# A change to a kernel

A Trainium2 kernel in raw Bass. Each change is traced through the code before it is run; then its result is given, and at the end why.

## The inputs

From the reference program:

~~~python
kernel_name = 'mk_rec_standalone_d1_rec_r8_f6c60e'
_drawn_inputs = setup_inputs
def setup_inputs(seed: int=0):
    np.random.seed(seed)
    _w = jnp.asarray
    def _rec_inputs():
        import jax
        import jax.numpy as jnp
        _rk = jax.random.key(seed)
        r_x = -0.000520686 + 1.00062 * jax.random.normal(jax.random.fold_in(_rk, 1), (512, 32, 32), jnp.float32)
        return r_x
    r_x = _rec_inputs()
    def _L0_rec_setup():
        import jax, jax.numpy as jnp
        import numpy as np
        def _cin(x, Ws, bs):
            B, F, D = x.shape
            h = x
            directs = []
            n_layers = len(Ws)
            for i, (W, b) in enumerate(zip(Ws, bs)):
                O = W.shape[0]
                H = h.shape[1]
                z = jnp.einsum('bhd,bmd,ohm->bod', h, x, W.reshape(O, H, F))
                z = jax.nn.relu(z + b[None, :, None])
                if i < n_layers - 1:
                    half = O // 2
                    h, direct = (z[:, :half, :], z[:, half:, :])
                else:
                    direct = z
                directs.append(direct)
            out = jnp.concatenate(directs, axis=1)
            return jnp.sum(out, axis=-1)
        key = jax.random.key(seed)
        ks = jax.random.split(key, 4)
        B, F, D = (256, 32, 32)
        x = jax.random.normal(ks[0], (B, F, D), dtype=jnp.float32)
        W0 = jax.random.normal(ks[1], (128, 32 * F), dtype=jnp.float32) * 0.05
        W1 = jax.random.normal(ks[2], (128, 64 * F), dtype=jnp.float32) * 0.05
        W2 = jax.random.normal(ks[3], (1, 64 * F), dtype=jnp.float32) * 0.05
        return {'x': x, 'W0': W0, 'b0': jnp.zeros((128,), jnp.float32), 'W1': W1, 'b1': jnp.zeros((128,), jnp.float32), 'W2': W2, 'b2': jnp.zeros((1,), jnp.float32)}
    _L0_rec_all = _L0_rec_setup()
    _L0_rec_in = {k: v for k, v in _L0_rec_all.items() if k in ('W0', 'b0', 'W1', 'b1', 'W2', 'b2')}
    del _L0_rec_all
    return {'r_x': r_x, 'L0_rec_W0': _L0_rec_in['W0'], 'L0_rec_b0': _L0_rec_in['b0'], 'L0_rec_W1': _L0_rec_in['W1'], 'L0_rec_b1': _L0_rec_in['b1'], 'L0_rec_W2': _L0_rec_in['W2'], 'L0_rec_b2': _L0_rec_in['b2']}
def setup_inputs(seed=0):
    import zlib
    import numpy as np
    out = dict(_drawn_inputs(seed))
    spreads = {'L0_rec_b0': (0.0, 0.1), 'L0_rec_b1': (0.0, 0.1)}
    factors = {}
    for name, (base, spread) in spreads.items():
        noise = np.random.default_rng([zlib.crc32(name.encode()), seed]).standard_normal(out[name].shape)
        drawn = base * np.exp(spread * noise) if base else spread * noise
        out[name] = jnp.asarray(drawn.astype(out[name].dtype))
    for name, factor in factors.items():
        out[name] = (out[name] * factor).astype(out[name].dtype)
    return out
~~~

## The kernel

This version passes the check below. Lines that stand in the diff are not repeated here, as marked.

~~~python
from contextlib import ExitStack
import concourse.bass as bass
from concourse import mybir
F32 = mybir.dt.float32
F32R = mybir.dt.float32r
BF16 = mybir.dt.bfloat16
ALU = mybir.AluOpType
ACT = mybir.ActivationFunctionType
AX_X = mybir.AxisListType.X
P = 128
FIELDS = 32
D = 32
CHUNK = 512
PAIR = 2 * CHUNK
HALF = 64
T0 = 5
T1 = 16
SLOTS = T0 + T1
SYM_ROWS = 16 * FIELDS + FIELDS // 2
PARTS = 3
RING = 7
XE_RING = 3
AHEAD = 4
# ... lines 24 to 30 stand in the diff
    def __init__(self, i, k, last=False):
        first = T0 if last else 0
        self.k, self.i = k, i
        self.layer1 = k >= T0
        self.pair = i if self.layer1 else i + 1
        self.tile = k - T0 if self.layer1 else k
        self.before = T0 + SLOTS * i + (k - first)
        self.done = self.before + 1
        place = T0 + k - first if not last else T0 + SLOTS * i + k - first
# ... lines 40 to 45 stand in the diff
    def __init__(self, k):
        self.k, self.layer1, self.pair, self.tile = k, False, 0, k
        self.before, self.done = k, k + 1
# ... lines 49 to 61 stand in the diff
            return ctx.enter_context(nc.sbuf_tensor(name, shape, dt))
        def psum(name, shape):
            return ctx.enter_context(nc.psum_tensor(name, shape, F32))
        def sem(name):
            return ctx.enter_context(nc.semaphore(name))
        w0a = sb("w0a", [P, T0, P])
        w0b = sb("w0b", [P, T0, P])
        w1s = sb("w1s", [P, T1, P])
        w0_hi = sb("w0_hi", [P, T0, P], F32R)
        w0_lo = sb("w0_lo", [P, T0, P], F32R)
        w1_hi = sb("w1_hi", [P, T1, P], F32R)
        w1_lo = sb("w1_lo", [P, T1, P], F32R)
        w2s = sb("w2s", [HALF, FIELDS])
        b0s = sb("b0s", [P, 1])
        b1s = sb("b1s", [P, 1])
# ... lines 77 to 90 stand in the diff
        h1 = sb("h1", [P, PAIR])
# ... lines 92 to 105 stand in the diff
        small_loaded = sem("small_loaded")
        final_loaded = sem("final_loaded")
# ... lines 108 to 123 stand in the diff
        lo_vector_ready = sem("lo_vector_ready")
        lo_pool_ready = sem("lo_pool_ready")
        slot_done = sem("slot_done")
        h1_ready = sem("h1_ready")
        direct0_ready = sem("direct0_ready")
        direct1_ready = sem("direct1_ready")
        h2_ready = sem("h2_ready")
        direct_summed = sem("direct_summed")
        u_ready = sem("u_ready")
        v_ready = sem("v_ready")
        z2_summed = sem("z2_summed")
        z2_ready = sem("z2_ready")
        turned = sem("turned")
        z2_final = sem("z2_final")
# ... lines 138 to 224 stand in the diff
        @block.tensor
# ... lines 226 to 232 stand in the diff
                xp = xp1 if slot.layer1 else xp0
                pe.matmul(xe[:, slot.xe[c], :], sels[:, slot.k, :], xp[:, c * CHUNK:(c + 1) * CHUNK],
                          start=True, stop=True).then_inc(xe_ready, 1)
            def contract(slot, c):
                acc = acc1 if slot.layer1 else acc0
                w_hi, w_lo, tiles = (w1_hi, w1_lo, T1) if slot.layer1 else (w0_hi, w0_lo, T0)
# ... lines 239 to 245 stand in the diff
                    pe.wait_ge(lo_vector_ready if slot.on_vector else lo_pool_ready, slot.lo)
# ... lines 247 to 265 stand in the diff
                after = [] if is_last else [Slot(i + 1, k, before_last) for k in range(T0 if before_last else 0, SLOTS)]
                ahead = slots[AHEAD:] + after[:AHEAD]
                for n, slot in enumerate(slots):
                    if slot.k == 0:
                        pe.wait_ge(h1_ready, 2 * (i + 1))
                        pe.wait_ge(direct0_ready, i + 1)
                    if slot.k == T0 and not is_first:
                        pe.wait_ge(direct1_ready, i)
                        pe.wait_ge(h2_ready, i)
# ... lines 275 to 296 stand in the diff
                    contract(slot, c)
            body(0, is_first=True)
            with pe.Fori(1, last - 1) as i:
# ... lines 300 to 308 stand in the diff
                if r >= 2:
                    pe.wait_ge(res_ready, 2 * (r - 1))
                for half in range(2):
                    rows = slice(half * HALF, (half + 1) * HALF)
                    start = half * B_PAIR + r
# ... lines 314 to 336 stand in the diff
                if not isinstance(slot.done, int) or slot.done > RING:
                    dve.wait_ge(slot_done, slot.done - RING)
                other = h1 if slot.layer1 else x4
                for c in range(2):
                    cols = slice(c * CHUNK, (c + 1) * CHUNK)
                    dve.wait_ge(xe_ready, 2 * slot.before + c + 1)
                    dve.tensor_tensor(prod[:, slot.ring, cols], xe[:, slot.xe[c], :], other[:, cols],
# ... lines 344 to 349 stand in the diff
                for n, slot in enumerate(slots):
                    multiply(slot)
                    if n >= LO_LAG and slots[n - LO_LAG].on_vector:
                        make_lo(slots[n - LO_LAG])
                    after(slot)
                for slot in slots[-LO_LAG:]:
                    if slot.on_vector:
                        make_lo(slot)
# ... lines 358 to 380 stand in the diff
                    dve.wait_ge(x4_loaded, 64 * (i + 2))
                slots_of([Slot(i, k, is_last) for k in range(T0 if is_last else 0, SLOTS)], after)
# ... lines 383 to 394 stand in the diff
                    dve.tensor_copy(res[:, r, half * HALF:(half + 1) * HALF], acc[:, r % 2, 0:HALF]).then_inc(res_ready, 1)
            dve.wait_ge(z2_final, 1)
            dve.tensor_copy(res[:, :, P:P + 1], xe[:, 2, 0:4].rearrange("p (r a) -> p r a", a=1)).then_inc(res_ready, 1)
        @block.gpsimd
        def _(pool):
            def slots_of(slots):
# ... lines 401 to 406 stand in the diff
            with pool.Fori(0, last) as i:
                slots_of([Slot(i, k) for k in range(SLOTS)])
# ... lines 409 to 428 stand in the diff
            def leave_layer0(i, done, is_first=False):
                act.wait_ge(slot_done, done)
                if not is_first:
                    act.wait_ge(prod_ready, 2 * (T0 + SLOTS * i))
                for half in range(2):
                    act.activation(h1[half * HALF:(half + 1) * HALF, :],
                                   acc0[0:HALF, :, :].rearrange("p c n -> p (c n)"), ACT.Relu,
                                   bias=b0s[0:HALF, :]).then_inc(h1_ready, 1)
                if not is_first:
                    act.wait_ge(direct_summed, i)
                act.activation(direct[0:HALF, :], acc0[HALF:P, :, :].rearrange("p c n -> p (c n)"), ACT.Relu,
                               bias=b0s[HALF:P, :]).then_inc(direct0_ready, 1)
            def leave_layer1(i, done):
                act.wait_ge(slot_done, done)
                act.wait_ge(direct_summed, i + 1)
                act.activation(h2[:, :], acc1[0:HALF, :, :].rearrange("p c n -> p (c n)"), ACT.Relu,
# ... lines 445 to 464 stand in the diff
            with act.Fori(1, last) as i:
# ... lines 466 to 472 stand in the diff
    import concourse.bacc as bacc
# ... lines 474 to 479 stand in the diff
    straight = np.ascontiguousarray(w0[:, a, b].T)
    mirrored = np.ascontiguousarray(w0[:, b[fields:], a[fields:]].T)
    w1 = np.asarray(L0_rec_W1).reshape(P, HALF, T1, 2).transpose(3, 1, 2, 0)
# ... lines 483 to 501 stand in the diff
           for n, v in arrays.items()}
    out = nc.dram_tensor("out_0", (samples, P + 1), F32, kind="ExternalOutput").ap()
    cin_kernel(nc, *ins.values(), out)
    r = run_bass_kernel_spmd(nc, [{f"in_{n}": v for n, v in arrays.items()}], core_ids=[0])
    return r.results[0]["out_0"]
~~~

## The check

Each version is built for the chip and then run in the instruction-level simulator with its race detector on. The run must end, and the outputs must be finite and agree with the reference within bounds. A version can fail by a data race, a semaphore race, a deadlock, NaN or inf, wrong values, a read of memory that it has not written, or a refusal by the build. The simulator fills memory that was never written with NaN and refuses most reads of bytes that still belong to an earlier tile.

## Change 1, to the kernel above

~~~diff
--- before.py
+++ after.py
@@ -24,7 +24,9 @@
 LO_ON_VECTOR = (2, 6, 8, 10, 12, 14, 16, 18)
 LO_LAG = 2
 B_PAIR = PAIR // D
-Z2_COLS = PAIR // P
+BLOCKS = PAIR // P
+Q = PAIR // 4
+STACKED = T0 - 1
 def count_lo(k, on_vector, first=0):
     return sum((s in LO_ON_VECTOR) == on_vector for s in range(first, k + 1))
 class Slot:
@@ -40,6 +42,7 @@
         self.ring = place % RING
         self.xe = [(2 * place + c) % XE_RING for c in range(2)]
         self.on_vector = k in LO_ON_VECTOR
+        self.stacked = k == STACKED
         self.lo = (count_lo(T0 - 1, self.on_vector) + count_lo(SLOTS - 1, self.on_vector) * i
                    + count_lo(k, self.on_vector, first))
 class FirstSlot(Slot):
@@ -49,13 +52,14 @@
         self.ring = k % RING
         self.xe = [(2 * k + c) % XE_RING for c in range(2)]
         self.on_vector = k in LO_ON_VECTOR
+        self.stacked = k == STACKED
         self.lo = count_lo(k, self.on_vector)
-def cin_kernel(nc, x, w0_straight, w0_mirrored, b0, w1, b1, w2, b2, sel, ident, pick_chunk, pick_b, out):
+def cin_kernel(nc, x, x_cols, w0_straight, w0_mirrored, b0, w1, b1, w2, b2, sel, ident, pick_b, out):
     n_cols = x.shape[1]
     pairs = n_cols // PAIR
     last = pairs - 1
     q_cols = n_cols // 4
-    early = PAIR
+    groups = [slice(0, Q), slice(Q, 4 * Q), slice(4 * Q, q_cols)]
     samples = n_cols // D
     with ExitStack() as ctx:
         def sb(name, shape, dt=F32):
@@ -77,14 +81,13 @@
         b2s = sb("b2s", [P, 1])
         sels = sb("sels", [PARTS * FIELDS, SLOTS, P], BF16)
         idents = sb("idents", [P, P])
-        pick_chunks = sb("pick_chunks", [HALF, 2])
         pick_bs = sb("pick_bs", [P, 4])
         xq = sb("xq", [P, q_cols])
         xq_parts = sb("xq_parts", [P, PARTS, q_cols], BF16)
         xp0 = sb("xp0", [PARTS * FIELDS, PAIR], BF16)
         xp1 = sb("xp1", [PARTS * FIELDS, PAIR], BF16)
         x4 = sb("x4", [P, PAIR])
-        xv = sb("xv", [HALF, CHUNK])
+        xt = sb("xt", [P, n_cols // P * FIELDS])
         prod = sb("prod", [P, RING, PAIR])
         hi = sb("hi", [P, RING, PAIR], F32R)
         lo = sb("lo", [P, RING, PAIR], F32R)
@@ -92,14 +95,15 @@
         h2 = sb("h2", [HALF, PAIR])
         direct = sb("direct", [P, PAIR])
         sums = sb("sums", [P, samples + B_PAIR])
-        v = sb("v", [HALF, CHUNK])
-        z2 = sb("z2", [P, Z2_COLS * pairs])
+        v = sb("v", [P, BLOCKS * FIELDS])
+        z2_in = sb("z2_in", [P, BLOCKS * pairs])
+        z2 = sb("z2", [P, BLOCKS * pairs])
         res = sb("res", [P, 4, P + 1])
         xe = psum("xe", [P, XE_RING, CHUNK])
         acc0 = psum("acc0", [P, 2, CHUNK])
         acc1 = psum("acc1", [P, 2, CHUNK])
         uz = psum("uz", [P, CHUNK])
-        parts_dram = nc.dram_tensor("parts_scratch", (PARTS, FIELDS, n_cols), BF16, kind="Internal").ap()
+        parts_dram = nc.dram_tensor("parts_scratch", (P, PARTS, q_cols), BF16, kind="Internal").ap()
         w0_zeroed = sem("w0_zeroed")
         w0_loaded = sem("w0_loaded")
         w1_loaded = sem("w1_loaded")
@@ -108,16 +112,14 @@
         w0_summed = sem("w0_summed")
         w_hi_ready = sem("w_hi_ready")
         w_lo_ready = sem("w_lo_ready")
-        xq_loaded = sem("xq_loaded")
-        xq_late_loaded = sem("xq_late_loaded")
+        xq_loaded = [sem(f"xq_loaded{g}") for g in range(3)]
         part_ready = sem("part_ready")
         rest_ready = sem("rest_ready")
-        early_stored = sem("early_stored")
-        late_stored = sem("late_stored")
+        parts_stored = [sem(f"parts_stored{g}") for g in range(3)]
         xp0_loaded = sem("xp0_loaded")
         xp1_loaded = sem("xp1_loaded")
         x4_loaded = sem("x4_loaded")
-        xv_loaded = sem("xv_loaded")
+        xt_loaded = sem("xt_loaded")
         xe_ready = sem("xe_ready")
         prod_ready = sem("prod_ready")
         hi_ready = sem("hi_ready")
@@ -138,87 +140,68 @@
         res_ready = sem("res_ready")
         stored = sem("stored")
         block = ctx.enter_context(nc.Block())
-        x_q = x.rearrange("m (q j i) -> j m q i", j=4, i=PAIR // 4)
-        parts_q = parts_dram.rearrange("r m (q j i) -> r j m q i", j=4, i=PAIR // 4)
-        parts_all = parts_dram.rearrange("r m n -> (r m) n")
-        def wait_parts(eng, step, late):
-            eng.wait_ge(part_ready, step + PARTS * late)
+        x_q = x.rearrange("m (q j i) -> j m q i", j=4, i=Q)
+        parts_q = parts_dram.rearrange("(j m) r n -> r m j n", j=4)
         @block.sync
         def _(sp):
-            early_q = early // (PAIR // 4)
-            for j in range(4):
-                rows = slice(j * FIELDS, (j + 1) * FIELDS)
-                sp.dma_start(xq[rows, 0:early].rearrange("p (q i) -> p q i", i=PAIR // 4),
-                             x_q[j][:, 0:early_q, :]).then_inc(xq_loaded, 16)
-            def wait_layer0(q):
-                halves = 2 * T0 if isinstance(q, int) else 2 * (T0 + SLOTS * (q - 2) + T0)
-                sp.wait_ge(xe_ready, halves)
-                sp.wait_ge(prod_ready, halves)
+            def load_xq(g):
+                cols = groups[g]
+                for j in range(4):
+                    sp.dma_start(xq[j * FIELDS:(j + 1) * FIELDS, cols].rearrange("p (q i) -> p q i", i=Q),
+                                 x_q[j][:, cols.start // Q:cols.stop // Q, :]).then_inc(xq_loaded[g], 16)
+            def store_parts(g):
+                sp.wait_ge(part_ready, PARTS * (g + 1))
+                sp.dma_start(parts_dram[:, :, groups[g]], xq_parts[:, :, groups[g]]).then_inc(parts_stored[g], 16)
+            def load_parts(xp, q, loaded):
+                for r in range(PARTS):
+                    sp.dma_start(xp[r * FIELDS:(r + 1) * FIELDS, :].rearrange("p (j i) -> p j i", i=Q),
+                                 parts_q[r][:, :, bass.ds(q * Q, Q)]).then_inc(loaded, 16)
             def load_x4(q):
                 for j in range(4):
                     sp.dma_start(x4[j * FIELDS:(j + 1) * FIELDS, :], x[:, bass.ds(q * PAIR, PAIR)]).then_inc(x4_loaded, 16)
-            def load_xv(q):
-                if not isinstance(q, int) or q > 0:
-                    sp.wait_ge(v_ready, q)
-                for c in range(2):
-                    sp.dma_start(xv[c * FIELDS:(c + 1) * FIELDS, :],
-                                 x[:, bass.ds(q * PAIR + c * CHUNK, CHUNK)]).then_inc(xv_loaded, 16)
-            def load_xp0(q):
-                sp.dma_start(xp0[:, :], parts_all[:, bass.ds(q * PAIR, PAIR)]).then_inc(xp0_loaded, 16)
-            def load_xp1(q):
-                if not isinstance(q, int) or q > 0:
-                    sp.wait_ge(xe_ready, 2 * (T0 + SLOTS * q))
-                sp.dma_start(xp1[:, :], parts_all[:, bass.ds(q * PAIR, PAIR)]).then_inc(xp1_loaded, 16)
-            sp.dma_start(sels[:, :, :], sel).then_inc(small_loaded, 16)
+            load_xq(0)
+            load_xq(1)
             sp.wait_ge(w0_zeroed, 3)
-            whole = 4 * P
+            whole, rest, edge = 4 * P, SYM_ROWS - 4 * P, P - FIELDS
             sp.dma_start(w0a[:, 0:4, :], w0_straight[0:whole, :].rearrange("(t p) o -> p t o", p=P)).then_inc(w0_loaded, 16)
-            sp.dma_start(w0a[0:SYM_ROWS - whole, 4, :], w0_straight[whole:SYM_ROWS, :]).then_inc(w0_loaded, 16)
-            edge = P - FIELDS
             sp.dma_start(w0b[FIELDS:P, 0, :], w0_mirrored[0:edge, :]).then_inc(w0_loaded, 16)
             sp.dma_start(w0b[:, 1:4, :], w0_mirrored[edge:edge + 3 * P, :].rearrange("(t p) o -> p t o", p=P)).then_inc(w0_loaded, 16)
-            sp.dma_start(w0b[0:SYM_ROWS - whole, 4, :], w0_mirrored[edge + 3 * P:, :]).then_inc(w0_loaded, 16)
+            for j in range(3):
+                rows = slice(j * FIELDS, j * FIELDS + rest)
+                sp.dma_start(w0a[rows, STACKED, :], w0_straight[whole:, :]).then_inc(w0_loaded, 16)
+                sp.dma_start(w0b[rows, STACKED, :], w0_mirrored[edge + 3 * P:, :]).then_inc(w0_loaded, 16)
+            sp.dma_start(sels[:, :, :], sel).then_inc(small_loaded, 16)
+            store_parts(0)
             load_x4(0)
+            sp.wait_ge(parts_stored[0], 16)
+            load_parts(xp0, 0, xp0_loaded)
+            load_parts(xp1, 0, xp1_loaded)
             sp.dma_start(w1s[:, :, :], w1).then_inc(w1_loaded, 16)
+            store_parts(1)
             sp.dma_start(b0s[:, :], b0).then_inc(small_loaded, 16)
             sp.dma_start(b1s[:, :], b1).then_inc(small_loaded, 16)
             sp.dma_start(w2s[:, :], w2.rearrange("a (h m) -> (a h) m", m=FIELDS)).then_inc(small_loaded, 16)
             sp.dma_start(b2s[:, :], b2).then_inc(small_loaded, 16)
-            sp.dma_start(pick_chunks[:, :], pick_chunk).then_inc(small_loaded, 16)
-            load_xv(0)
-            def store_parts(r, lo_q, hi_q, done):
-                for j in range(4):
-                    rows = slice(j * FIELDS, (j + 1) * FIELDS)
-                    cols = slice(lo_q * (PAIR // 4), hi_q * (PAIR // 4))
-                    sp.dma_start(parts_q[r, j][:, lo_q:hi_q, :],
-                                 xq_parts[rows, r, cols].rearrange("p (q i) -> p q i", i=PAIR // 4)).then_inc(done, 16)
-            for r in range(PARTS):
-                wait_parts(sp, r + 1, 0)
-                store_parts(r, 0, early_q, early_stored)
-            for j in range(4):
-                rows = slice(j * FIELDS, (j + 1) * FIELDS)
-                sp.dma_start(xq[rows, early:].rearrange("p (q i) -> p q i", i=PAIR // 4),
-                             x_q[j][:, early_q:, :]).then_inc(xq_late_loaded, 16)
+            sp.wait_ge(parts_stored[1], 16)
+            sp.wait_ge(xe_ready, 2 * T0)
+            load_parts(xp0, 1, xp0_loaded)
+            sp.wait_ge(prod_ready, 2 * T0)
+            load_x4(1)
+            load_xq(2)
+            sp.dma_start(xt[:, :], x_cols).then_inc(xt_loaded, 16)
             sp.dma_start(idents[:, :], ident).then_inc(final_loaded, 16)
             sp.dma_start(pick_bs[:, :], pick_b).then_inc(final_loaded, 16)
-            sp.wait_ge(early_stored, 16 * 4 * PARTS)
-            load_xp0(0)
-            load_xp1(0)
-            wait_layer0(1)
-            load_xp0(1)
-            load_x4(1)
-            for r in range(PARTS):
-                wait_parts(sp, r + 1, 1)
-                store_parts(r, early_q, q_cols // (PAIR // 4), late_stored)
-            load_xp1(1)
-            sp.wait_ge(late_stored, 16 * 4 * PARTS)
+            store_parts(2)
+            sp.wait_ge(parts_stored[2], 16)
             with sp.Fori(2, pairs) as q:
-                wait_layer0(q)
-                load_xp0(q)
+                sp.wait_ge(xe_ready, 2 * (T0 + SLOTS * (q - 2) + T0))
+                sp.wait_ge(prod_ready, 2 * (T0 + SLOTS * (q - 2) + T0))
+                load_parts(xp0, q, xp0_loaded)
                 load_x4(q)
-                load_xv(q - 1)
-                load_xp1(q)
-            load_xv(last)
+                sp.wait_ge(xe_ready, 2 * (T0 + SLOTS * (q - 1)))
+                load_parts(xp1, q - 1, xp1_loaded)
+            sp.wait_ge(xe_ready, 2 * (T0 + SLOTS * last))
+            load_parts(xp1, last, xp1_loaded)
             sp.wait_ge(res_ready, 9)
             sp.dma_start(out.rearrange("(q r) c -> q r c", r=4), res[:, :, :]).then_inc(stored, 16)
             sp.wait_ge(stored, 16)
@@ -226,7 +209,7 @@
         def _(pe):
             def spread(slot, c):
                 if c == 0 and slot.tile == 0:
-                    pe.wait_ge(xp1_loaded if slot.layer1 else xp0_loaded, 16 * (slot.pair + 1))
+                    pe.wait_ge(xp1_loaded if slot.layer1 else xp0_loaded, 16 * PARTS * (slot.pair + 1))
                 n = 2 * slot.before + c
                 if not isinstance(n, int) or n >= XE_RING:
                     pe.wait_ge(prod_ready, n - XE_RING + 1)
@@ -239,7 +222,14 @@
                 cols = slice(c * CHUNK, (c + 1) * CHUNK)
                 if c == 0:
                     pe.wait_ge(hi_ready, slot.done)
+                    if slot.stacked:
+                        pe.wait_ge(lo_vector_ready if slot.on_vector else lo_pool_ready, slot.lo)
                 first, final = slot.tile == 0, slot.tile == tiles - 1
+                if slot.stacked:
+                    mm = pe.matmul(acc[:, c, :], w_hi[:, slot.tile, :], hi[:, slot.ring, cols], start=False, stop=True)
+                    if c == 1:
+                        mm.then_inc(slot_done, 1)
+                    return
                 pe.matmul(acc[:, c, :], w_hi[:, slot.tile, :], hi[:, slot.ring, cols], start=first, stop=False)
                 pe.matmul(acc[:, c, :], w_lo[:, slot.tile, :], hi[:, slot.ring, cols], start=False, stop=False)
                 if c == 0:
@@ -247,19 +237,12 @@
                 mm = pe.matmul(acc[:, c, :], w_hi[:, slot.tile, :], lo[:, slot.ring, cols], start=False, stop=final)
                 if c == 1:
                     mm.then_inc(slot_done, 1)
-            def wait_layer2_u(i):
+            def layer2(i):
                 pe.wait_ge(h2_ready, i + 1)
-            def layer2_u(i):
-                for c in range(2):
-                    mm = pe.matmul(uz[c * FIELDS:(c + 1) * FIELDS, :], w2s[:, :], h2[:, c * CHUNK:(c + 1) * CHUNK],
+                for a in range(BLOCKS):
+                    mm = pe.matmul(uz[:, a * FIELDS:(a + 1) * FIELDS], h2[:, a * P:(a + 1) * P], w2s[:, :],
                                    start=True, stop=True)
                 mm.then_inc(u_ready, 1)
-            def layer2_z(i):
-                pe.wait_ge(v_ready, i + 1)
-                for a in range(CHUNK // P):
-                    mm = pe.matmul(uz[:, a:a + CHUNK // P + 1:CHUNK // P], v[:, a * P:(a + 1) * P], pick_chunks[:, :],
-                                   start=True, stop=True)
-                mm.then_inc(z2_summed, 1)
             def body(i, is_first=False, is_last=False, before_last=False):
                 first_k = T0 if is_last else 0
                 slots = [Slot(i, k, is_last) for k in range(first_k, SLOTS)]
@@ -275,22 +258,17 @@
                     for c in range(2):
                         if n < len(ahead):
                             spread(ahead[n], c)
-                        if c == 1 and slot.k == T0 + 3 and not is_first:
-                            wait_layer2_u(i - 1)
                         contract(slot, c)
-                    if not is_first:
-                        if slot.k == T0 + 3:
-                            layer2_u(i - 1)
-                        if slot.k == T0 + 9:
-                            layer2_z(i - 1)
-            pe.wait_ge(small_loaded, 16 * 6)
+                    if slot.k == T0 + 3 and not is_first:
+                        layer2(i - 1)
+            pe.wait_ge(small_loaded, 16 * 5)
             opening = [FirstSlot(k) for k in range(T0)]
             ahead = opening + [Slot(0, k) for k in range(AHEAD)]
             for slot in ahead[:AHEAD]:
                 for c in range(2):
                     spread(slot, c)
             pe.wait_ge(w_hi_ready, 2)
-            pe.wait_ge(w_lo_ready, 2)
+            pe.wait_ge(w_lo_ready, 3)
             for n, slot in enumerate(opening):
                 for c in range(2):
                     spread(ahead[n + AHEAD], c)
@@ -300,9 +278,7 @@
                 body(i)
             body(last - 1, before_last=True)
             body(last, is_last=True)
-            wait_layer2_u(last)
-            layer2_u(last)
-            layer2_z(last)
+            layer2(last)
             pe.wait_ge(final_loaded, 32)
             pe.wait_ge(direct_summed, pairs + 1)
             for r in range(4):
@@ -314,23 +290,28 @@
                     mm = pe.transpose((acc0, acc1)[half][:, r % 2, 0:HALF],
                                       sums[rows, start:start + samples - 3:4], idents[rows, rows])
                 mm.then_inc(turned, 1)
-            pe.wait_ge(z2_ready, pairs)
+            pe.wait_ge(z2_ready, 1)
             pe.matmul(xe[:, 2, 0:4], z2[:, :], pick_bs[:, :], start=True, stop=True).then_inc(z2_final, 1)
         @block.vector
         def _(dve):
             dve.memset(w0a[:, 4, :], 0.0).then_inc(w0_zeroed, 1)
             dve.memset(w0b[:, 4, :], 0.0).then_inc(w0_zeroed, 1)
             dve.memset(w0b[0:FIELDS, 0, :], 0.0).then_inc(w0_zeroed, 1)
-            def cut(step, late):
-                cols = slice(early, q_cols) if late else slice(0, early)
-                wait_parts(dve, step + 1, late)
+            def cut(step, g):
+                cols = groups[g]
+                dve.wait_ge(part_ready, PARTS * g + step + 1)
                 dve.tensor_tensor(xq[:, cols], xq[:, cols], xq_parts[:, step, cols], ALU.subtract).then_inc(rest_ready, 1)
             cut(0, 0)
             cut(1, 0)
-            dve.wait_ge(w0_loaded, 16 * 5)
+            dve.wait_ge(w0_loaded, 16 * 9)
             dve.tensor_tensor(w0a[:, :, :], w0a[:, :, :], w0b[:, :, :], ALU.add).then_inc(w0_summed, 1)
             dve.wait_ge(w_hi_ready, 1)
             dve.tensor_tensor(w0_lo[:, :, :], w0a[:, :, :], w0_hi[:, :, :].bitcast(F32), ALU.subtract).then_inc(w_lo_ready, 1)
+            mid = slice(FIELDS, 2 * FIELDS)
+            dve.tensor_tensor(w0_hi[mid, STACKED, :], w0a[mid, STACKED, :], w0_hi[mid, STACKED, :].bitcast(F32),
+                              ALU.subtract).then_inc(w_lo_ready, 1)
+            cut(0, 1)
+            cut(1, 1)
             dve.wait_ge(w_hi_ready, 2)
             dve.tensor_tensor(w1_lo[:, :, :], w1s[:, :, :], w1_hi[:, :, :].bitcast(F32), ALU.subtract).then_inc(w_lo_ready, 1)
             def multiply(slot):
@@ -344,6 +325,7 @@
                                       ALU.mult).then_inc(prod_ready, 1)
             def make_lo(slot):
                 dve.wait_ge(hi_ready, slot.done)
+                assert not slot.stacked
                 dve.tensor_tensor(lo[:, slot.ring, :], prod[:, slot.ring, :], hi[:, slot.ring, :].bitcast(F32),
                                   ALU.subtract).then_inc(lo_vector_ready, 1)
             def slots_of(slots, after):
@@ -358,23 +340,26 @@
             def sum_direct(i, rows):
                 dve.tensor_reduce(sums[rows, bass.ds(i * B_PAIR, B_PAIR)],
                                   direct[rows, :].rearrange("p (b d) -> p b d", d=D), AX_X, ALU.add).then_inc(direct_summed, 1)
-            def make_v(i):
-                dve.wait_ge(xv_loaded, 32 * (i + 1))
+            def layer2(i):
                 dve.wait_ge(u_ready, i + 1)
-                dve.tensor_tensor(v[:, :], uz[0:HALF, :], xv[:, :], ALU.mult).then_inc(v_ready, 1)
+                dve.tensor_tensor(v[:, :], uz[:, 0:BLOCKS * FIELDS],
+                                  xt[:, bass.ds(i * (BLOCKS * FIELDS), BLOCKS * FIELDS)], ALU.mult).then_inc(v_ready, 1)
+                dve.wait_ge(v_ready, i + 1)
+                dve.tensor_reduce(z2_in[:, bass.ds(i * BLOCKS, BLOCKS)], v[:, :].rearrange("p (a m) -> p a m", m=FIELDS),
+                                  AX_X, ALU.add).then_inc(z2_summed, 1)
             def body(i, is_first=False, is_last=False):
                 def after(slot):
                     if slot.k == T0 - 1:
                         dve.wait_ge(h1_ready, 2 * (i + 1))
                     if is_first and slot.k in (T0 + 1, T0 + 4):
-                        cut(0 if slot.k == T0 + 1 else 1, 1)
+                        cut(0 if slot.k == T0 + 1 else 1, 2)
                     if slot.k == T0 + 3:
                         dve.wait_ge(direct0_ready, i + 1)
                         if not is_first:
                             dve.wait_ge(direct1_ready, i)
                         sum_direct(i, slice(0, HALF) if is_first else slice(0, P))
                     if slot.k == T0 + 6 and not is_first:
-                        make_v(i - 1)
+                        layer2(i - 1)
                 if is_last:
                     dve.wait_ge(h1_ready, 2 * (i + 1))
                 else:
@@ -383,12 +368,13 @@
             dve.wait_ge(x4_loaded, 64)
             slots_of([FirstSlot(k) for k in range(T0)], lambda slot: None)
             body(0, is_first=True)
+            dve.wait_ge(xt_loaded, 16)
             with dve.Fori(1, last) as i:
                 body(i)
             body(last, is_last=True)
             dve.wait_ge(direct1_ready, pairs)
             sum_direct(pairs, slice(HALF, P))
-            make_v(last)
+            layer2(last)
             for r in range(4):
                 dve.wait_ge(turned, r + 1)
                 for half, acc in enumerate((acc0, acc1)):
@@ -401,6 +387,11 @@
                 for slot in slots:
                     if not slot.on_vector:
                         pool.wait_ge(hi_ready, slot.done)
+                        if slot.stacked:
+                            rows = slice(2 * FIELDS, 3 * FIELDS)
+                            pool.tensor_tensor(hi[rows, slot.ring, :], prod[rows, slot.ring, :],
+                                               hi[rows, slot.ring, :].bitcast(F32), ALU.subtract).then_inc(lo_pool_ready, 1)
+                            continue
                         pool.tensor_tensor(lo[:, slot.ring, :], prod[:, slot.ring, :], hi[:, slot.ring, :].bitcast(F32),
                                            ALU.subtract).then_inc(lo_pool_ready, 1)
             slots_of([FirstSlot(k) for k in range(T0)])
@@ -409,20 +400,22 @@
             slots_of([Slot(last, k, True) for k in range(T0, SLOTS)])
         @block.scalar
         def _(act):
-            def part(step, late):
-                cols = slice(early, q_cols) if late else slice(0, early)
+            def part(step, g):
+                cols = groups[g]
                 if step:
-                    act.wait_ge(rest_ready, step + 2 * late)
+                    act.wait_ge(rest_ready, step + 2 * g)
                 else:
-                    act.wait_ge(xq_late_loaded if late else xq_loaded, 64)
+                    act.wait_ge(xq_loaded[g], 64)
                 act.activation(xq_parts[:, step, cols], xq[:, cols], ACT.Copy).then_inc(part_ready, 1)
             for step in range(PARTS):
                 part(step, 0)
             act.wait_ge(w0_summed, 1)
             act.activation(w0_hi[:, :, :], w0a[:, :, :], ACT.Copy).then_inc(w_hi_ready, 1)
+            for step in range(PARTS):
+                part(step, 1)
             act.wait_ge(w1_loaded, 16)
             act.activation(w1_hi[:, :, :], w1s[:, :, :], ACT.Copy).then_inc(w_hi_ready, 1)
-            act.wait_ge(small_loaded, 16 * 6)
+            act.wait_ge(small_loaded, 16 * 5)
             def make_hi(slot):
                 act.wait_ge(prod_ready, 2 * slot.done)
                 act.activation(hi[:, slot.ring, :], prod[:, slot.ring, :], ACT.Copy).then_inc(hi_ready, 1)
@@ -445,20 +438,14 @@
                                bias=b1s[0:HALF, :]).then_inc(h2_ready, 1)
                 act.activation(direct[HALF:P, :], acc1[HALF:P, :, :].rearrange("p c n -> p (c n)"), ACT.Relu,
                                bias=b1s[HALF:P, :]).then_inc(direct1_ready, 1)
-            def leave_layer2(i):
-                act.wait_ge(z2_summed, i + 1)
-                act.activation(z2[:, bass.ds(i * Z2_COLS, Z2_COLS)], uz[:, 0:Z2_COLS], ACT.Relu,
-                               bias=b2s[:, :]).then_inc(z2_ready, 1)
             def body(i, is_first=False, is_last=False):
                 leave_layer0(i, T0 if is_first else T0 + SLOTS * (i - 1) + T0, is_first)
                 for slot in [Slot(i, k, is_last) for k in range(T0 if is_last else 0, SLOTS)]:
                     make_hi(slot)
                     if not is_first and slot.k == (T0 if is_last else T0 - 2):
                         leave_layer1(i - 1, T0 + SLOTS * i)
-                    if not is_first and slot.k == T0 + 12:
-                        leave_layer2(i - 1)
                     if is_first and slot.k in (T0, T0 + 3, T0 + 6):
-                        part((slot.k - T0) // 3, 1)
+                        part((slot.k - T0) // 3, 2)
             for k in range(T0):
                 make_hi(FirstSlot(k))
             body(0, is_first=True)
@@ -466,7 +453,8 @@
                 body(i)
             body(last, is_last=True)
             leave_layer1(last, T0 + SLOTS * last + T1)
-            leave_layer2(last)
+            act.wait_ge(z2_summed, pairs)
+            act.activation(z2[:, :], z2_in[:, :], ACT.Relu, bias=b2s[:, :]).then_inc(z2_ready, 1)
 def kernel(r_x, L0_rec_W0, L0_rec_b0, L0_rec_W1, L0_rec_b1, L0_rec_W2, L0_rec_b2):
     import numpy as np
     import ml_dtypes
@@ -474,6 +462,7 @@
     from concourse.bass_utils import run_bass_kernel_spmd
     samples, fields, d = r_x.shape
     x = np.ascontiguousarray(np.asarray(r_x).transpose(1, 0, 2)).reshape(fields, samples * d)
+    x_cols = np.ascontiguousarray(x.reshape(fields, -1, P).transpose(2, 1, 0)).reshape(P, -1)
     w0 = np.asarray(L0_rec_W0).reshape(P, fields, fields)
     pairs = [(m, (m + s) % fields) for s in range(17) for m in range(fields if s < 16 else fields // 2)]
     a, b = np.array(pairs).T
@@ -483,19 +472,20 @@
     w1 = np.ascontiguousarray(w1).reshape(P, T1, P)
     sel = np.zeros((PARTS, fields, SLOTS, P), np.float32)
     for row, (_, m2) in enumerate(pairs):
-        sel[:, m2, row // P, row % P] = 1
+        copies = 3 if row // P == STACKED else 1
+        for copy in range(copies):
+            sel[:, m2, row // P, row % P + copy * FIELDS] = 1
     for t in range(T1):
         for half in range(2):
             sel[:, 2 * t + half, T0 + t, half * HALF:(half + 1) * HALF] = 1
     sel = sel.reshape(PARTS * fields, SLOTS, P).astype(ml_dtypes.bfloat16)
     ident = np.eye(P, dtype=np.float32)
-    pick_chunk = np.repeat(np.eye(2, dtype=np.float32), fields, axis=0)
     pick_b = np.repeat(np.eye(4, dtype=np.float32), d, axis=0)
     arrays = {
-        "x": x, "w0_straight": straight, "w0_mirrored": mirrored,
+        "x": x, "x_cols": x_cols, "w0_straight": straight, "w0_mirrored": mirrored,
         "b0": np.asarray(L0_rec_b0).reshape(P, 1), "w1": w1, "b1": np.asarray(L0_rec_b1).reshape(P, 1),
         "w2": np.asarray(L0_rec_W2), "b2": np.ascontiguousarray(np.broadcast_to(np.asarray(L0_rec_b2).reshape(1, 1), (P, 1))),
-        "sel": sel, "ident": ident, "pick_chunk": pick_chunk, "pick_b": pick_b,
+        "sel": sel, "ident": ident, "pick_b": pick_b,
     }
     nc = bacc.Bacc("TRN2", target_bir_lowering=False, num_devices=1)
     ins = {n: nc.dram_tensor(f"in_{n}", v.shape, mybir.dt.from_np(v.dtype), kind="ExternalInput").ap()
~~~

### Trace

1. Hunks in order.
- Constants: `BLOCKS`=8, `Q`=256, `STACKED`=4, `slot.stacked`; `groups` = columns 0:256, 256:1024, 1024:4096 (`n_cols`=16384, `pairs`=16, `last`=15).
- Buffers: `xv` becomes `xt` [128,4096]; `v` [128,256]; new `z2_in` [128,128]; `parts_dram` becomes (128,3,4096).
- Semaphores: `xq_loaded[g]`, `parts_stored[g]`, `xt_loaded`.
- Sync: new loaders; tile 4 of `w0a`/`w0b` loaded three times; `xp1` loads reordered; `small_loaded` has 5 DMAs, `w0_loaded` 9.
- PE: `xp*_loaded` waits times `PARTS`; one matmul for the stacked slot; `layer2` replaces the u and z steps; `w_lo_ready` 3; `z2_ready` 1.
- Vector: three groups of `cut`; new in-place subtract on `w0_hi[mid, STACKED, :]`; new `layer2`.
- Pool: the stacked slot subtracts into `hi` rows 64:96.
- Scalar: `part` by group; `leave_layer2` removed; one final Relu.
- Host: `x_cols`, triple `sel` columns.

2. The new Vector instruction and its neighbour. The lines are:
`dve.wait_ge(w_hi_ready, 1)`
`dve.tensor_tensor(w0_lo[:, :, :], w0a[:, :, :], w0_hi[:, :, :].bitcast(F32), ALU.subtract).then_inc(w_lo_ready, 1)`
`dve.tensor_tensor(w0_hi[mid, STACKED, :], w0a[mid, STACKED, :], w0_hi[mid, STACKED, :].bitcast(F32), ALU.subtract).then_inc(w_lo_ready, 1)`
The first reads all of `w0_hi`: partitions 0:128, 640 elements each. The second writes partitions 32:64, elements 512:640, that is bytes 2048 to 2560 of the row, which are the last bytes the first one reads. The wait on `w_hi_ready` orders both after the Scalar write of `w0_hi`. It does not order them against each other. Is there a wait on `w_lo_ready` between them? None is printed; only `mid = slice(...)` stands there, and the hunk shows both lines whole. The Trainium skill, page "VectorE: DVE Perf Modes", says the drain after an instruction is a gap between starts and not a fence, and that an instruction that is not held starts before earlier ones finish. It measures the read-after-write case; for write-after-read on one engine the Trainium skill does not say that queue order suffices. Its hold model would hold the second instruction, since the start quadrant moves from 0 to 1, but that page calls this a model, and it is no semaphore edge. Finding: a write of `w0_hi[32:64, 4, :]` with no semaphore after the read of the same bytes, on every schedule, before the first contraction.

3. Do similar pairs in the code close by a chain? `cut` reads and writes `xq` after `part_ready`, which follows `rest_ready` of the earlier `cut`. `layer2` puts `dve.wait_ge(v_ready, i + 1)` between the write of `v` and the reduce. Those carry a semaphore; the pair in step 2 carries none.

4. `part_ready` and `rest_ready`. Scalar order: group 0 gives 1..3, group 1 gives 4..6, group 2 gives 7..9. `cut(step, g)` waits 1, 2; 4, 5; 7, 8 and raises `rest_ready` to 1, 2; 3, 4; 5, 6. `part` waits `step + 2 * g` = 1, 2; 3, 4; 5, 6. `store_parts` waits 3, 6, 9. A cycle at start? Scalar `part(1, 1)` needs `cut(0, 1)`, which follows `w_hi_ready` 1, raised before `part(0, 1)`. `w1s` is issued after `parts_stored[0]`, which needs only group 0. All counts are reachable.

5. Load counts. `w0_loaded`: 3 + 2×3 = 9, wait `16 * 9`. `small_loaded`: `sels`, `b0s`, `b1s`, `w2s`, `b2s` = 5, waits `16 * 5`; the last four follow `store_parts(1)`, which needs `part_ready` 6, raised before Scalar's `small_loaded` wait. `rest` = 528 − 512 = 16; `w0_mirrored` has 496 rows, and 96 + 384 = 480 leaves 16. Rows 0:16, 32:48, 64:80 are disjoint and follow `w0_zeroed` 3.

6. `xp1` loads. Pair 1 loads in trip q=2 after `xe_ready` 2×(5+21)=52, the last spread of body 0. PE needs it for `Slot(1, 5)` at 48×2=96. Trip 2 first waits `prod_ready` 20 (`Slot(0, 4)`, done 10), and `xp0(2)` is issued before the wait at 52, while PE spreads `Slot(1, 0)` at n=52: no cycle. Trip 15 loads pair 14 after 2×(5+294)=598. The tail waits 2×(5+315)=640, the last spread of body 14, and brings the count to 48×16=768, which PE awaits. One pair is in flight per semaphore, so each wait means three full DMAs. Pair 1 of `xp0` needs columns 256:512, closed by `sp.wait_ge(parts_stored[1], 16)`; pairs 4 onward by `parts_stored[2]`.

7. Group 2 timing. `load_xq(2)` follows `prod_ready` 10, reached in the opening slots; Scalar awaits it at `Slot(0, 5)`. Sync stalls in `store_parts(2)` until `Slot(0, 11)`; nothing in body 0 needs trip 2's loads before the lookahead at slot 17. `dve.wait_ge(xt_loaded, 16)` precedes the first `layer2`.

8. Stacked arithmetic. `sel` repeats 16 columns at offsets 0, 32, 64; `x4` repeats fields every 32 partitions, so `prod` holds three copies. Block 0: weight hi × product hi. Block 1: weight lo × product hi. Block 2: weight hi × product lo, written by Pool after `hi_ready` and awaited by `lo_pool_ready` (4 is not in `LO_ON_VECTOR`, so the assert holds and the count is unchanged). The remaining rows carry zero weights. The next Scalar write of that `hi` slot follows `prod_ready`, which follows `slot_done`. Pool's operands are SBUF, all at partition 64. `w0_lo` tile 4 is no longer used, so values would survive step 2.

9. `layer2` on PE. Eight matmuls, K=64, M=128, N=32, fill `uz[:, 0:256]`, each complete in itself; the Trainium skill, page "PSUM — Partial Sum Buffer", says a first matmul clears bits, not data. Is the next write of `uz` ordered after Vector's read? `layer2(i-1)` on Vector stands after slot 11 of body i. PE's next `layer2` stands at slot 8 of body i+1, after `prod_ready` increments of later Vector instructions, and `dve.wait_ge(v_ready, i + 1)` precedes those. For the tail, `layer2(last)` waits `h2_ready` 16, after the last `slot_done`. Ordered. The multiply has one PSUM input.

10. `v` reuse. The reduce of pair i reads `v`; the multiply of pair i+1 waits `u_ready`, reached through `prod_ready` of later Vector instructions, not through `z2_summed`. That edge leans on Vector completion order and comes later than step 2. `xt[p, (8i+a)*32+m]` matches `x_cols`; `z2_in` column 8i+a holds four samples, picked by `pick_bs`. `z2_summed` reaches 16 = `pairs`.

11. Space per partition: `prod`, `hi`, `lo` 84 KiB; `xq`, `xq_parts`, `xt` 56; weights 34; `h1`, `h2`, `direct`, `x4` 16; `sels`, `xp0`, `xp1` 9.3; the rest about 7. About 206.4 KiB, so bytes: 86016 + 57344 + 34816 + 16384 + 9472 + `sums` 2176 + `res` 2064 + `v` 1024 + `z2`, `z2_in`, `idents` 1536 + small 156 = 210988, under about 208 KiB, before padding.

12. Weighing. Counts, layouts and values close. Space fits by about 1,800 bytes before padding, so a refusal is possible but not shown. The fault present on every schedule and met earliest is step 2, the unguarded overwrite of `w0_hi[mid, STACKED, :]`. The forecast is a data race report there; a pass follows only if queue order counts for write-after-read.

Verdict before the run: it fails with a data race (chance of passing: 30 in 100).

### Result

The version failed with a data race.

~~~text
RaceCondition: Single-core race (core 0)
WRITE(w0_hi) without proper synchronization with prior op READ(w0_hi) which is DVE instruction #7, but this WRITE is only synchronized with DVE instructions through #6.
Prior Instruction I-1501 : DVE TensorTensor wait:S[w_hi_ready]>=1 out=[dt.float32r@w0_lo_set:[[640, 128], [1, 640]]] in=[dt.float32@w0a_set:[[640, 128], [1, 640]], dt.float32@w0_hi_set:[[640, 128], [1, 640]]] op=AluOpType.subtract  update:S[w_lo_ready]++1
Current Instruction I-1502 : DVE TensorTensor out=[dt.float32r@w0_hi_set+20992:[[640, 32], [1, 128]]] in=[dt.float32@w0a_set+20992:[[640, 32], [1, 128]], dt.float32@w0_hi_set+20992:[[640, 32], [1, 128]]] op=AluOpType.subtract  update:S[w_lo_ready]++1
~~~

## Trying a fix

Step 2 found this fault. Instruction #7, I-1501, reads all of `w0_hi`; I-1502 overwrites 32 partitions by 128 elements of it, synchronized only through #6. The repair must wait on I-1501's own `w_lo_ready` increment, count 1, before I-1502.

~~~diff
--- before.py
+++ after.py
@@ -309,4 +309,5 @@
             dve.tensor_tensor(w0_lo[:, :, :], w0a[:, :, :], w0_hi[:, :, :].bitcast(F32), ALU.subtract).then_inc(w_lo_ready, 1)
             mid = slice(FIELDS, 2 * FIELDS)
+            dve.wait_ge(w_lo_ready, 1)
             dve.tensor_tensor(w0_hi[mid, STACKED, :], w0a[mid, STACKED, :], w0_hi[mid, STACKED, :].bitcast(F32),
                               ALU.subtract).then_inc(w_lo_ready, 1)
~~~

The first increment of `w_lo_ready` belongs to the full read, so the added wait orders the overwrite behind it. Increments 2 and 3 follow on Vector, and the tensor engine still awaits 3, so no count or cycle changes. No bytes are added. The remaining risk is a hidden fault: `v` is reused under an indirect chain through `prod_ready` and `u_ready`, and the new stacked values and layer 2 have not yet been compared. Chance of passing: 87 in 100.

The patched version failed with a data race.

~~~text
RaceCondition: Serialization hazard (Pool instruction with Q7 core 4 reading SBUF partitions 64-79 then Pool instruction with Q7 core 0 reading SBUF partitions 64-79): the earlier instruction is Pool instruction #8 and engine Pool is only synchronized with Pool instructions through #6 when the current instruction issues; two Q7 cores both reading, or both writing, the same 16 SBUF partitions at the same time can corrupt data and hang the Pool engine (seen on trn2 hardware). Make the Pool engine wait for the earlier instruction's completion before it issues the current one.
Earlier instruction:
I-2135 :  PL TensorTensor wait:S[hi_ready]>=4 out=[dt.float32r@lo_set+3072:[[7168, 128], [1, 1024]]] in=[dt.float32@prod_set+3072:[[7168, 128], [1, 1024]], dt.float32@hi_set+3072:[[7168, 128], [1, 1024]]] op=AluOpType.subtract  update:S[lo_pool_ready]++1
Current instruction:
[cut]
~~~

### A second try, on top of the first

The first fault is gone; another that it hid now shows. I-2135 is Pool instruction #8, opening slot 3: all 128 partitions, so core 4 serves 64-79. The current instruction is cut, but core 0 on 64-79 identifies the stacked slot's new subtract, whose operands start at partition 64. Pool is synchronized only through #6. The `slot.stacked` branch sets this off. In the bodies the next full subtract has the same slip in the other direction. A repair needs a Pool wait on each side. `lo_pool_ready` counts Pool subtracts, and `slot.lo` includes the stacked one, so `slot.lo - 1` is the earlier completion: 3 in the opening, from slots 0, 1, 3, and 7 + 13i in body i. Waiting for `slot.lo` afterwards covers the other side, keeping the in-place layout.

~~~diff
--- before.py
+++ after.py
@@ -391,6 +391,8 @@
                         if slot.stacked:
                             rows = slice(2 * FIELDS, 3 * FIELDS)
+                            pool.wait_ge(lo_pool_ready, slot.lo - 1)
                             pool.tensor_tensor(hi[rows, slot.ring, :], prod[rows, slot.ring, :],
                                                hi[rows, slot.ring, :].bitcast(F32), ALU.subtract).then_inc(lo_pool_ready, 1)
+                            pool.wait_ge(lo_pool_ready, slot.lo)
                             continue
                         pool.tensor_tensor(lo[:, slot.ring, :], prod[:, slot.ring, :], hi[:, slot.ring, :].bitcast(F32),
~~~

Both neighbours of every stacked subtract are now separated from it by completion waits, across loop trips too. Each wait names an increment already issued by Pool, so neither adds a cycle; later increments follow the waits, and no count or byte changes. An off-by-one in `slot.lo` would stall or race, but the opening and body arithmetic agree. The reuse of `v` and the numerical comparison remain the larger risks, as neither has been reported on yet. Chance of passing: 85 in 100.

The patched version passed the check.

The patched version passed; it was not run on a chip. The two Pool waits cure the Pool hazard and give up overlap around each stacked Pool subtract. The wait on `w_lo_ready` only quiets the check, since the bytes at stake in that pair are never used, as shown below. No run tested either Pool wait alone. The first try's "The repair must wait" is false: narrowing the `w0_lo` subtract to tiles 0:4 would also part the ranges. "A repair needs a Pool wait on each side" is false too: Vector could do the stacked subtract.

## Why change 1 failed

The rule comes from the first message: queue order on Vector does not order a write after an earlier read. Before the change no printed later Vector instruction wrote `w0_hi`.

The code settles that only the checker objects to this pair: an early write could spoil only tile 4 of `w0_lo`, and `contract` returns for `slot.stacked` before any `w_lo` matmul. The Trainium skill, page "VectorE: DVE Perf Modes", has a hold model that would delay the write because the start quadrant changes.

The second message gives another rule: two Q7 cores must not both read, or both write, the same 16 partitions at once. Cores are counted from the operand's start partition, so the same partitions change core when the start changes. The earlier code was safe because its printed Pool subtracts all started at partition 0. This hazard is real on trn2.

The trace in hindsight. Step 2 decided the first fault: it named the read, the write and the missing wait. One figure is off: the 210988 bytes that step 11 sums are about 206.0 KiB, not the 206.4 KiB it states.

The first result settles step 12's doubt: the checker does not accept queue order for this write after a read. Space was no obstacle, since the build accepted the kernel.

Step 8 noted that Pool's operands all start at partition 64 but did not ask which Q7 core then serves them; the second fault lay there. With the waits in place the stacked values passed the comparison. The `v` reuse doubted in step 10 stands unchanged in the patched version, which passed; `u_ready` follows `prod_ready` increments of later Vector instructions.

To carry over. When a change adds an in-place write to part of a buffer on Vector, compare its range with what every earlier Vector instruction reads, unless a semaphore wait already orders that instruction before the write. A whole-buffer read left over from the old code can overlap it; either a narrower range or a semaphore wait then parts the two. On Pool, compare start partitions as well: a compute instruction that starts elsewhere can hand the same partitions to another Q7 core. If it stays on Pool, its neighbours that share those partitions must be ordered against it by completion waits or explicit drains, one before it and one before the next of them, unless existing waits already do so.
